# A change to a kernel

A Trainium2 kernel in raw Bass for eight cores. Each change is traced through the code before it is run; then its result is given, and at the end why.

## The inputs

From the reference program:

~~~python
kernel_name = 'mk_lm_tower_d1_tok_ids2048_r4_8c0732'
~~~

The reference program's inputs, by name, type and shape, before any split over the cores:

~~~text
x: int32 [8, 256]
L0_tok_emb: float32 [12500, 75]
L0_tok_W: float32 [75, 512]
L0_tok_b: float32 [512]
L0_attn_Wq: float32 [512, 512]
L0_attn_Wk: float32 [512, 512]
L0_attn_Wv: float32 [512, 512]
L0_attn_Wo: float32 [512, 512]
L0_attn_lambda_q1: float32 [16]
L0_attn_lambda_k1: float32 [16]
L0_attn_lambda_q2: float32 [16]
L0_attn_lambda_k2: float32 [16]
L0_attn_subln_weight: float32 [32]
L0_ffn_w13: float32 [2816, 512]
L0_ffn_w2: float32 [512, 1408]
L0_ffn_norm_w: float32 [1408]
~~~

## The kernel

This version passes the check below.

~~~python
import numpy as np
import concourse.bass as bass
from concourse import mybir
from concourse.alu_op_type import AluOpType as ALU
from contextlib import ExitStack
F32 = mybir.dt.float32
BF16 = mybir.dt.bfloat16
I32 = mybir.dt.int32
ACT = mybir.ActivationFunctionType
AX = mybir.AxisListType
CORES = 8
T, D, E = 256, 512, 75
E1 = E + 1
H, HD = 16, 16
VD = 2 * HD
F = 1408
P = 128
KD = D // P
KF = F // P
TT = T // P
HC = P // VD
NCH = H // HC
UNITS = TT * H
PAIRS = UNITS // 2
HH = H // 2
LAMBDA_INIT = 0.8 - 0.6 * float(np.exp(-0.3 * 12))
EPS = 1e-5
ROOT_D = float(np.sqrt(np.float32(D)))
ROUND = 1.5 * 2.0 ** 23
CHUNKS = [(0, 512), (512, 512), (1024, 384)]
NC = len(CHUNKS)
WARM_UPS = 20
HALF = D // 2
KEEP_UPS = 1
SLOTS = 6
IQ_HALVES = [(0, 6), (6, KF)]
W2_PIECES = [(0, 3), (3, 6), (6, 9), (9, KF)]
RSTD, AMAX, SCALE, INV, RMS, AMAX2, SCALE2, INV2, VAR, MS, MINUS = range(11)
def schedule():
    jobs = [("WU", 0), ("EC", 0), ("ET", 0), ("GW", (0, 0)), ("VT", 0), ("EM", 0), ("EM", 1), ("LN", 0), ("LN", 1), ("GW", (1, 0)), ("VS", 0),
            ("QK", 0), ("S", 0), ("LM", 0), ("QK", 1), ("LM", 1), ("GW", (0, 1)), ("GW", (1, 1))]
    early = {6: [("SQ", (0, 0))], 10: [("SQ", (0, 1))], 11: [("WO", (0, 0)), ("WO", (0, 1))], 14: [("SQ", (1, 0))]}
    middle = {
        6: [("MS", (0, 0))], 8: [("AT", (0, 0))], 10: [("MS", (0, 1))], 11: [("AT", (0, 1))], 12: [("L1", 0)], 13: [("L2", 0)], 14: [("MS", (1, 0))],
        15: [("AT", (1, 0))],
    }
    end = {
        0: [("GW", (2, 0)), ("GW", (2, 1)), ("V", 0), ("V", 1)], 1: [("QK", 2)], 3: [("QK", 3)],
        5: [("US", (0, 0))], 7: [("RB", (0, 0))],
        9: [("US", (0, 1))], 10: [("RB", (0, 1))], 11: [("WO", (0, 2)), ("WO", (0, 3))], 12: [("KU", 4)],
        13: [("KU", 6), ("US", (1, 0)), ("L3", 0)], 14: [("QT", 0), ("RB", (1, 0)), ("U1", (0, 0))], 15: [("U3", (0, 0)), ("G1", (0, 0))],
        16: [("U1", (0, 1))],
    }
    for t in range(PAIRS + 2):
        units = [u for u in (2 * t, 2 * t + 1) if u < UNITS]
        mixed = 1 <= t <= PAIRS
        if t + 1 < PAIRS:
            jobs += [("S", t + 1)]
        jobs += early.get(t, [])
        if units:
            jobs += [("MAX", t)]
        if mixed:
            jobs += [("RS", t - 1), ("RT", t - 1), ("MIX", t - 1)]
        jobs += [("EXP", u) for u in units]
        jobs += middle.get(t, [])
        if mixed:
            jobs += [("DT", t - 1)]
        if t >= 3 and t % 2 == 1:
            jobs += [("AV", t // 2 - 1)]
        jobs += end.get(t, [])
    jobs += [("US", (1, 1)), ("WO", (1, 0)), ("WO", (1, 1)), ("SQ", (1, 1)), ("MS", (1, 1)), ("G1", (0, 1)), ("U3", (0, 1)), ("RB", (1, 1)),
             ("AT", (1, 1)), ("G2", (0, 0)), ("G3", (0, 0)), ("WO", (1, 2)), ("WO", (1, 3)), ("L1", 1), ("U1", (0, 2)),
             ("L2", 1), ("L3", 1), ("GA", (0, 0)), ("G2", (0, 1)), ("G3", (0, 1)), ("G1", (0, 2)), ("U3", (0, 2)), ("QT", 1), ("GA", (0, 1)),
             ("G2", (0, 2)), ("G3", (0, 2)), ("U1", (1, 0)), ("GA", (0, 2)), ("U3", (1, 0)), ("I1", 0), ("I2", (0, 0)), ("I2", (0, 1)), ("G1", (1, 0)),
             ("G2", (1, 0)), ("G3", (1, 0)), ("U1", (1, 1)), ("IT", (0, 0)), ("U3", (1, 1)), ("IT", (0, 1)), ("GA", (1, 0)), ("G1", (1, 1)), ("G2", (1, 1)), ("G3", (1, 1)),
             ("U1", (1, 2)), ("U3", (1, 2)), ("GA", (1, 1)), ("G1", (1, 2)), ("DN", (0, 0)), ("DN", (0, 1)), ("G2", (1, 2)), ("G3", (1, 2)), ("GA", (1, 2)),
             ("I1", 1), ("I2", (1, 0)), ("I2", (1, 1)), ("IT", (1, 0)), ("IT", (1, 1)), ("Y", 0), ("DN", (1, 0)), ("DN", (1, 1)), ("Y", 1)]
    return jobs
SCHEDULE = schedule()
G_ORDER = [n for kind, n in SCHEDULE if kind == "GW"]
PE_KINDS = ("WU", "KU", "ET", "VT", "EM", "GW", "VS", "QK", "V", "S", "DT", "AV", "SQ", "RB", "WO", "QT", "U1", "U3", "IT", "DN")
FIXED_BANKS = {
    ("WU", 0): 0, ("ET", 0): 4, ("VT", 0): 6, ("EM", 0): 7, ("EM", 1): 5, ("VS", 0): 6, ("V", 0): 5, ("V", 1): 6,
    ("GW", (0, 0)): 0, ("GW", (1, 0)): 1, ("GW", (0, 1)): 7, ("GW", (1, 1)): 5, ("GW", (2, 0)): 7, ("GW", (2, 1)): 6,
    ("NORM", (0, 0)): 7, ("NORM", (0, 1)): 7, ("NORM", (1, 0)): 0, ("NORM", (1, 1)): 0,
    ("WO", 0): 7, ("WO", 1): 2, ("QT", 0): 7, ("QT", 1): 0,
    ("U1", (0, 0)): 1, ("U3", (0, 0)): 7, ("U1", (0, 1)): 3, ("U3", (0, 1)): 4, ("U1", (0, 2)): 5, ("U3", (0, 2)): 1,
    ("U1", (1, 0)): 3, ("U3", (1, 0)): 4, ("U1", (1, 1)): 5, ("U3", (1, 1)): 7, ("U1", (1, 2)): 1, ("U3", (1, 2)): 3,
    ("IT", (0, 0)): 0, ("IT", (0, 1)): 2, ("DN", 0): 6, ("IT", (1, 0)): 0, ("IT", (1, 1)): 2, ("DN", 1): 4,
}
BANK_OF_STAGE = {"SQ": "NORM", "MS": "NORM", "RB": "NORM", "AT": "NORM", "G1": "U1", "G2": "U3"}
def banks_of(kind, n):
    if kind in BANK_OF_STAGE:
        return [FIXED_BANKS[BANK_OF_STAGE[kind], n]]
    if kind == "S":
        return [2 * (n % 2), 2 * (n % 2) + 1]
    if kind in ("MAX", "EXP"):
        return [n % 4]
    if kind == "QK":
        return [(2, 3), (4, 6), (6, 7), (6, 7)][n]
    if kind == "DT":
        return [4]
    if kind == "KU":
        return [7]
    if kind == "AV":
        return [5 + n // 2 % 2]
    if kind in ("WO", "DN"):
        return [FIXED_BANKS[kind, n[0]]]
    return [FIXED_BANKS[kind, n]] if (kind, n) in FIXED_BANKS else []
def need(eng, sem, value):
    if value > 0:
        eng.wait_ge(sem, value)
class Steps:
    def __init__(self, eng, sem):
        self.eng, self.sem, self.done = eng, sem, 0
    def __call__(self, ins):
        self.done += 1
        ins.then_inc(self.sem, 1)
        self.eng.wait_ge(self.sem, self.done)
def build(nc, ids, emb, tok_w, tok_b, wq_t, wk_t, wv_t, wo_t, lams, subln, w13_t, w2_t, norm_w, out):
    with ExitStack() as ctx:
        def sb(name, shape, dt=F32):
            return ctx.enter_context(nc.sbuf_tensor(name, shape, dt))
        def sem(name):
            return ctx.enter_context(nc.semaphore(name))
        w13 = sb("w13", [P, KD, 2 * F])
        weights = sb("weights", [P, 3 * KD * D])
        wqkv = weights[:, :].rearrange("p (m k e) -> p m k e", m=3, k=KD)
        w2 = weights[:, D:D + KF * D].rearrange("p (k d) -> p k d", k=KF)
        wo = sb("wo", [P, KD, D])
        emb_w, emb_c, emb_ct = sb("emb_w", [E1, D]), sb("emb_c", [E1, D]), sb("emb_ct", [P, KD, E1])
        g = sb("g", [E1, 3, D])
        vecs, vec_t = sb("vecs", [P, TT, E1]), sb("vec_t", [E1, TT, P])
        vs, vs_t = sb("vs", [P, TT, E1]), sb("vs_t", [E1, TT, P])
        q_all, k_split, k_all = sb("q_all", [P, NCH, T]), sb("k_split", [P, NCH, 2, T]), sb("k_all", [P, T])
        probs, d_t = sb("probs", [P, SLOTS, 2, T]), sb("d_t", [P, 4, 2, TT, P])
        u_sq, a_t = sb("u_sq", [P, D]), sb("a_t", [P, KD, P])
        h, v = sb("h", [P, TT, D]), sb("v", [P, TT, D])
        xn, relu, gated = sb("xn", [P, TT, D]), sb("relu", [P, 2, 512]), sb("gated", [P, TT, F])
        q, q_t = sb("q", [P, D], BF16), sb("q_t", [P, TT, KD, P])
        iq, iq_t = sb("iq", [P, F], BF16), sb("iq_t", [P, TT, KF, P])
        norm_b = sb("norm_b", [P, F])
        ident, ident_b = sb("ident", [P, P]), sb("ident_b", [P, P], BF16)
        half_mask, head_mask = sb("half_mask", [P, 2]), sb("head_mask", [P, HC])
        idx = sb("idx", [P, TT], I32)
        stats, mv = sb("stats", [P, TT, 6]), sb("mv", [P, TT, 2])
        stats_e, mv_e = sb("stats_e", [E1, 6]), sb("mv_e", [E1, 2])
        var_eps, rstd = sb("var_eps", [P, TT]), sb("rstd", [P, TT])
        minus_half = sb("minus_half", [P, HH])
        neg_max, sums = sb("neg_max", [P, UNITS, 2]), sb("sums", [P, UNITS, 2])
        ratio = sb("ratio", [P, UNITS])
        ms, rms = sb("ms", [P, TT, H]), sb("rms", [P, TT, H])
        rms_wide = sb("rms_wide", [P, D // 2])
        col, sum_sq, amax_3 = sb("ffn_col", [P, TT, 11]), sb("sum_sq", [P, TT, NC]), sb("amax_3", [P, TT, NC])
        lam_in, lam_p = sb("lam_in", [P, 4, HD]), sb("lam_p", [P, 2, HD])
        lam_s, lam_e, neg_lam = sb("lam_s", [P, 2]), sb("lam_e", [P, 2]), sb("neg_lam", [P, 1])
        subln_col = sb("subln_col", [P, 1])
        scores = [ctx.enter_context(nc.psum_tensor(f"scores{n}", [P, 1024], F32)) for n in range(2)]
        bank = [scores[n // 2][:, n % 2 * 512:(n % 2 + 1) * 512] for n in range(4)]
        bank += [ctx.enter_context(nc.psum_tensor(f"bank{n}", [P, 512], F32)) for n in range(4, 8)]
        idx_in, gathered, emb_w_in = sem("idx_in"), [sem("gathered0"), sem("gathered1")], sem("emb_w_in")
        w_in = [[sem(f"w_in{m}{half}") for half in range(2)] for m in range(3)]
        wo_in = sem("wo_in")
        lam_in_ok, norm_in = sem("lam_in_ok"), sem("norm_in")
        w13_in, w2_in = [sem(f"w13_in{n}") for n in range(2 * NC)], [sem(f"w2_in{n}") for n in range(len(W2_PIECES))]
        ident_zero, ident_ok, ident_b_ok, ones_ok, half_ok = sem("ident_zero"), sem("ident_ok"), sem("ident_b_ok"), sem("ones_ok"), sem("half_ok")
        masks_ok = sem("masks_ok")
        lam_sums, lam_exp, subln_ok = sem("lam_sums"), sem("lam_exp"), sem("subln_ok")
        emb_c_ok, emb_turned, emb_ct_ok, g_done, g_ok = sem("emb_c_ok"), sem("emb_turned"), sem("emb_ct_ok"), sem("g_done"), sem("g_ok")
        vec_turned, vec_t_ok, emb_done, h_ok = sem("vec_turned"), sem("vec_t_ok"), sem("emb_done"), sem("h_ok")
        var_ok, rstd_ok, vs_ok, vs_turned, vs_t_ok = sem("var_ok"), sem("rstd_ok"), sem("vs_ok"), sem("vs_turned"), sem("vs_t_ok")
        q_done, k_done, q_all_ok, k_split_ok, k_all_ok = sem("q_done"), sem("k_done"), sem("q_all_ok"), sem("k_split_ok"), sem("k_all_ok")
        v_done, v_ok = sem("v_done"), sem("v_ok")
        scored, max_ok, exp_ok, mixed_ok = sem("scored"), sem("max_ok"), sem("exp_ok"), sem("mixed_ok")
        rs_ok, rt_ok = sem("rs_ok"), sem("rt_ok")
        d_turned, d_t_ok, av_done = sem("d_turned"), sem("d_t_ok"), sem("av_done")
        u_sq_ok, ssq_done, ms_ok, rms_ok, rms_turned, rms_wide_ok, a_t_ok, wo_done = (
            sem("u_sq_ok"), sem("ssq_done"), sem("ms_ok"), sem("rms_ok"), sem("rms_turned"), sem("rms_wide_ok"), sem("a_t_ok"), sem("wo_done"))
        mean_ok, centred_ok, scale_ok, rounded_ok = sem("mean_ok"), sem("centred_ok"), sem("scale_ok"), sem("rounded_ok")
        var2_ok, rstd2_ok, biased_ok, q_ok = sem("var2_ok"), sem("rstd2_ok"), sem("biased_ok"), sem("q_ok")
        q_turned, q_t_ok, x1_done, x3_done = sem("q_turned"), sem("q_t_ok"), sem("x1_done"), sem("x3_done")
        relu_ok, relu_sq_ok, gated_ok = sem("relu_ok"), sem("relu_sq_ok"), sem("gated_ok")
        sums_ok, inner_ok, ms2_ok, rms2_ok = sem("sums_ok"), sem("inner_ok"), sem("ms2_ok"), sem("rms2_ok")
        biased2_ok, iq_ok, iq_turned, iq_t_ok = sem("biased2_ok"), sem("iq_ok"), sem("iq_turned"), sem("iq_t_ok")
        down_done, y_ok, y_stored = sem("down_done"), sem("y_ok"), [sem("y_stored0"), sem("y_stored1")]
        dve_step = sem("dve_step")
        def w13_piece(w, n):
            c0, w_ = CHUNKS[n // 2]
            return w[:, :, (n % 2) * F + c0:(n % 2) * F + c0 + w_]
        block = ctx.enter_context(nc.Block())
        @block.sync
        def _(sp):
            sp.dma_start(idx[:, :], ids).then_inc(idx_in, 16)
            sp.dma_start(emb_w[0:E, :], tok_w).then_inc(emb_w_in, 16)
            sp.dma_start(emb_w[E:E1, :], tok_b).then_inc(emb_w_in, 16)
            def load_half(m, src, half):
                cols = slice(half * HALF, (half + 1) * HALF)
                sp.dma_start(wqkv[:, m, :, cols], src.rearrange("(k p) e -> p k e", p=P)[:, :, cols]).then_inc(w_in[m][half], 16)
            load_half(0, wq_t, 0)
            load_half(1, wk_t, 0)
            for i in range(TT):
                sp.wait_ge(gathered[i], 16)
            load_half(0, wq_t, 1)
            load_half(1, wk_t, 1)
            for n, lv in enumerate(lams):
                sp.dma_start(lam_in[:, n, :], lv.partition_broadcast(P)).then_inc(lam_in_ok, 16)
            for half in range(2):
                load_half(2, wv_t, half)
            for r in range(HC):
                sp.dma_start(subln_col[r * VD:(r + 1) * VD, :], subln).then_inc(lam_in_ok, 16)
            sp.dma_start(wo[:, :, :], wo_t.rearrange("(k p) e -> p k e", p=P)).then_inc(wo_in, 16)
            for n in range(2 * NC):
                sp.dma_start(w13_piece(w13, n), w13_piece(w13_t.rearrange("(k p) f -> p k f", p=P), n)).then_inc(w13_in[n], 16)
            sp.dma_start(norm_b[:, :], norm_w.partition_broadcast(P)).then_inc(norm_in, 16)
            sp.wait_ge(g_done, 6)
            for n, (k0, k1) in enumerate(W2_PIECES):
                sp.dma_start(w2[:, k0:k1, :], w2_t.rearrange("(k p) d -> p k d", p=P)[:, k0:k1, :]).then_inc(w2_in[n], 16)
            for i in range(TT):
                sp.wait_ge(y_ok, i + 1)
                sp.dma_start(out[i * P:(i + 1) * P, :], h[:, i, :]).then_inc(y_stored[i], 16)
            for i in range(TT):
                sp.wait_ge(y_stored[i], 16)
        @block.gpsimd
        def _(pool):
            pool.memset(ident[:, :], 0.0).then_inc(ident_zero, 1)
            pool.wait_ge(ident_zero, 1)
            pool.affine_select(out=ident[:, :], in_=ident[:, :], compare_op=ALU.not_equal, fill=1.0,
                               base=0, pattern=[[-1, P]], channel_multiplier=1).then_inc(ident_ok, 1)
            pool.wait_ge(ones_ok, 1)
            pool.wait_ge(idx_in, 16)
            for i in range(TT):
                pool.indirect_dma_start(out=vecs[:, i, 0:E], out_offset=None, in_=emb,
                                        in_offset=bass.IndirectOffsetOnAxis(ap=idx[:, i:i + 1], axis=0)).then_inc(gathered[i], 16)
            pool.wait_ge(ident_ok, 1)
            pool.tensor_copy(ident_b[:, :], ident[:, :]).then_inc(ident_b_ok, 1)
            pool.wait_ge(half_ok, 1)
            def rsqrt(dst, src, n, ready, level, done):
                pool.wait_ge(ready, level)
                pool.tensor_tensor(dst, src, minus_half[:, 0:n], ALU.pow).then_inc(done, 1)
            for kind, n in SCHEDULE:
                if kind == "LN":
                    rsqrt(rstd[:, n:n + 1], var_eps[:, n:n + 1], 1, var_ok, n + 1, rstd_ok)
                elif kind == "MS":
                    i, half = n
                    heads = slice(half * HH, (half + 1) * HH)
                    rsqrt(rms[:, i, heads], ms[:, i, heads], HH, ms_ok, 2 * i + half + 1, rms_ok)
                elif kind == "QK" and n >= 2:
                    pool.wait_ge(masks_ok, 2)
                    pool.wait_ge(k_all_ok, n - 1)
                    for a in range(2):
                        pool.tensor_scalar(k_split[:, n, a, :], k_all[:, :], half_mask[:, a:a + 1], None, ALU.mult).then_inc(k_split_ok, 1)
                elif kind == "L1":
                    rsqrt(col[:, n, RSTD:RSTD + 1], col[:, n, VAR:VAR + 1], 1, var2_ok, n + 1, rstd2_ok)
                elif kind == "I1":
                    rsqrt(col[:, n, RMS:RMS + 1], col[:, n, MS:MS + 1], 1, ms2_ok, n + 1, rms2_ok)
                elif kind == "G3" and n != (1, NC - 1):
                    i, c = n
                    c0, w = CHUNKS[c]
                    if n == (0, 0):
                        pool.wait_ge(norm_in, 16)
                    pool.wait_ge(sums_ok, NC * i + c + 1)
                    pool.tensor_tensor(gated[:, i, c0:c0 + w], gated[:, i, c0:c0 + w], norm_b[:, c0:c0 + w], ALU.mult).then_inc(inner_ok, 1)
        @block.scalar
        def _(act):
            activation = nc.scalar.activation
            for kind, n in SCHEDULE:
                b = [bank[k] for k in banks_of(kind, n)]
                if kind == "ET":
                    act.wait_ge(emb_turned, 1)
                    activation(emb_ct[:, :, :], b[0][:, 0:KD * E1].rearrange("p (k e) -> p k e", k=KD), ACT.Copy).then_inc(emb_ct_ok, 1)
                elif kind == "VT":
                    act.wait_ge(vec_turned, 1)
                    activation(vec_t[:, :, :], b[0][0:E1, 0:T].rearrange("p (i t) -> p i t", i=TT), ACT.Copy).then_inc(vec_t_ok, 1)
                elif kind == "GW":
                    m, half = n
                    act.wait_ge(g_done, G_ORDER.index(n) + 1)
                    activation(g[:, m, half * HALF:(half + 1) * HALF], b[0][0:E1, 0:HALF], ACT.Copy,
                               scale=ROOT_D * (HD ** -0.5 if m == 0 else 1.0)).then_inc(g_ok, 1)
                elif kind == "VS":
                    act.wait_ge(vs_turned, 1)
                    activation(vs_t[:, :, :], b[0][0:E1, 0:T].rearrange("p (i t) -> p i t", i=TT), ACT.Copy).then_inc(vs_t_ok, 1)
                    for i in range(TT):
                        act.wait_ge(var_ok, i + 1)
                        activation(h[:, i, :], bank[FIXED_BANKS["EM", i]][:, :], ACT.Copy, scale=ROOT_D).then_inc(h_ok, 1)
                elif kind == "QK":
                    act.wait_ge(q_done, n + 1)
                    activation(q_all[:, n, :], b[0][:, 0:T], ACT.Copy).then_inc(q_all_ok, 1)
                elif kind == "V":
                    act.wait_ge(v_done, n + 1)
                    activation(v[:, n, :], b[0][:, :], ACT.Copy).then_inc(v_ok, 1)
                elif kind == "LM" and n == 1:
                    act.wait_ge(lam_sums, 1)
                    activation(lam_e[:, :], lam_s[:, :], ACT.Exp).then_inc(lam_exp, 1)
                elif kind == "EXP":
                    act.wait_ge(max_ok, n // 2 + 1)
                    need(act, d_turned, (n - SLOTS) // 2 + 1)
                    for a in range(2):
                        activation(probs[:, n % SLOTS, a, :], b[0][:, a * T:(a + 1) * T], ACT.Exp, bias=neg_max[:, n, a:a + 1],
                                   accum_out=sums[:, n, a:a + 1]).then_inc(exp_ok, 1)
                elif kind == "DT":
                    act.wait_ge(d_turned, n + 1)
                    need(act, av_done, n // 2 - 1)
                    activation(d_t[:, n % 4, :, :, :], b[0][:, :].rearrange("p (u j t) -> p u j t", u=2, j=TT), ACT.Copy).then_inc(d_t_ok, 1)
                elif kind == "US":
                    i, half = n
                    cols = slice(half * T, (half + 1) * T)
                    act.wait_ge(av_done, NCH * i + NCH // 2 * (half + 1))
                    need(act, ssq_done, 2 * (i - 1) + half + 1)
                    activation(u_sq[:, cols], bank[5 + half][:, 0:T], ACT.Square).then_inc(u_sq_ok, 1)
                elif kind == "RB":
                    i, half = n
                    act.wait_ge(rms_turned, 2 * i + half + 1)
                    need(act, a_t_ok, 2 * i + half)
                    act.wait_ge(subln_ok, 1)
                    activation(rms_wide[:, :], b[0][:, 0:T], ACT.Copy, scale=subln_col[:, 0:1]).then_inc(rms_wide_ok, 1)
                elif kind == "L1":
                    act.wait_ge(mean_ok, n + 1)
                    activation(xn[:, n, :], h[:, n, :], ACT.Identity, bias=col[:, n, MINUS:MINUS + 1]).then_inc(centred_ok, 1)
                elif kind == "L3":
                    act.wait_ge(scale_ok, n + 1)
                    activation(xn[:, n, :], xn[:, n, :], ACT.Copy, scale=col[:, n, SCALE:SCALE + 1], bias=ROUND).then_inc(rounded_ok, 1)
                    act.wait_ge(biased_ok, n + 1)
                    need(act, q_turned, n)
                    activation(q[:, :], xn[:, n, :], ACT.Copy, bias=-ROUND).then_inc(q_ok, 1)
                elif kind == "QT":
                    act.wait_ge(q_turned, n + 1)
                    activation(q_t[:, n, :, :], b[0][:, :].bitcast(BF16)[:, 0:D].rearrange("p (k t) -> p k t", k=KD), ACT.Copy).then_inc(q_t_ok, 1)
                elif kind == "G1":
                    i, c = n
                    c0, w = CHUNKS[c]
                    k = NC * i + c
                    act.wait_ge(x1_done, k + 1)
                    gate = relu[:, k % 2, 0:w]
                    need(act, sums_ok, k - 1)
                    activation(gate, b[0][:, 0:w], ACT.Relu, scale=col[:, i, INV:INV + 1]).then_inc(relu_ok, 1)
                    act.wait_ge(relu_ok, k + 1)
                    activation(gate, gate, ACT.Square).then_inc(relu_sq_ok, 1)
                elif kind == "G3":
                    i, c = n
                    c0, w = CHUNKS[c]
                    k = NC * i + c
                    act.wait_ge(gated_ok, k + 1)
                    activation(relu[:, k % 2, 0:w], gated[:, i, c0:c0 + w], ACT.Square, accum_out=sum_sq[:, i, c:c + 1]).then_inc(sums_ok, 1)
                elif kind == "I2":
                    i, half = n
                    k0, k1 = IQ_HALVES[half]
                    act.wait_ge(biased2_ok, 2 * i + half + 1)
                    need(act, iq_turned, 2 * (i - 1) + half + 1)
                    activation(iq[:, k0 * P:k1 * P], gated[:, i, k0 * P:k1 * P], ACT.Copy, bias=-ROUND).then_inc(iq_ok, 1)
                elif kind == "IT":
                    i, half = n
                    k0, k1 = IQ_HALVES[half]
                    act.wait_ge(iq_turned, 2 * i + half + 1)
                    activation(iq_t[:, i, k0:k1, :], b[0][:, :].bitcast(BF16)[:, 0:(k1 - k0) * P].rearrange("p (k t) -> p k t", t=P),
                               ACT.Copy).then_inc(iq_t_ok, 1)
        @block.vector
        def _(dve):
            vec = nc.vector
            step = Steps(dve, dve_step)
            vec.memset(vecs[:, :, :], 1.0).then_inc(ones_ok, 1)
            vec.memset(minus_half[:, :], -0.5).then_inc(half_ok, 1)
            dve.wait_ge(ident_ok, 1)
            vec.tensor_reduce(half_mask[:, :], ident[:, :].rearrange("p (b a s) -> p a b s", b=HC, a=2), AX.XY, ALU.add).then_inc(masks_ok, 1)
            vec.tensor_reduce(head_mask[:, :], ident[:, :].rearrange("p (b e) -> p b e", b=HC), AX.X, ALU.add).then_inc(masks_ok, 1)
            def c_(i, k):
                return col[:, i, k:k + 1]
            for kind, n in SCHEDULE:
                b = [bank[k] for k in banks_of(kind, n)]
                if kind == "EC":
                    dve.wait_ge(emb_w_in, 32)
                    step(vec.bn_stats(stats_e[:, :], emb_w[:, :]))
                    step(vec.bn_aggr(mv_e[:, :], stats_e[:, :]))
                    vec.tensor_scalar(emb_c[:, :], emb_w[:, :], mv_e[:, 0:1], None, ALU.subtract).then_inc(emb_c_ok, 1)
                elif kind == "LN":
                    dve.wait_ge(emb_done, n + 1)
                    step(vec.bn_stats(stats[:, n, :], bank[FIXED_BANKS["EM", n]][:, :]))
                    step(vec.bn_aggr(mv[:, n, :], stats[:, n, :]))
                    vec.tensor_scalar(var_eps[:, n:n + 1], mv[:, n, 1:2], float(D), EPS, ALU.mult, ALU.add).then_inc(var_ok, 1)
                elif kind == "VS":
                    for i in range(TT):
                        dve.wait_ge(rstd_ok, i + 1)
                        vec.tensor_scalar(vs[:, i, :], vecs[:, i, :], rstd[:, i:i + 1], None, ALU.mult).then_inc(vs_ok, 1)
                elif kind == "QK":
                    dve.wait_ge(masks_ok, 2)
                    dve.wait_ge(k_done, n + 1)
                    if n < 2:
                        for a in range(2):
                            vec.tensor_scalar(k_split[:, n, a, :], b[1][:, 0:T], half_mask[:, a:a + 1], None, ALU.mult).then_inc(k_split_ok, 1)
                    else:
                        need(dve, k_split_ok, 2 * n if n > 2 else 0)
                        vec.tensor_copy(k_all[:, :], b[1][:, 0:T]).then_inc(k_all_ok, 1)
                elif kind == "LM" and n == 0:
                    dve.wait_ge(lam_in_ok, 16 * (len(lams) + HC))
                    step(vec.tensor_tensor(lam_p[:, :, :], lam_in[:, 0:4:2, :], lam_in[:, 1:4:2, :], ALU.mult))
                    vec.tensor_reduce(lam_s[:, :], lam_p[:, :, :], AX.X, ALU.add).then_inc(lam_sums, 1)
                    vec.tensor_scalar(subln_col[:, :], subln_col[:, :], 1.0 - LAMBDA_INIT, None, ALU.mult).then_inc(subln_ok, 1)
                elif kind == "LM":
                    dve.wait_ge(lam_exp, 1)
                    step(vec.tensor_tensor(neg_lam[:, :], lam_e[:, 1:2], lam_e[:, 0:1], ALU.subtract))
                    step(vec.tensor_scalar(neg_lam[:, :], neg_lam[:, :], -LAMBDA_INIT, None, ALU.add))
                elif kind == "MAX":
                    dve.wait_ge(scored, n + 1)
                    vec.tensor_reduce(neg_max[:, 2 * n:2 * n + 2, :].rearrange("p u a -> p (u a)"), scores[n % 2][:, :].rearrange("p (a t) -> p a t", a=4),
                                      AX.X, ALU.max, negate=True).then_inc(max_ok, 1)
                elif kind == "RS":
                    dve.wait_ge(exp_ok, 4 * (n + 1))
                    us = slice(2 * n, 2 * n + 2)
                    vec.reciprocal(ratio[:, us], sums[:, us, 1]).then_inc(rs_ok, 1)
                elif kind == "RT":
                    dve.wait_ge(rs_ok, n + 1)
                    us = slice(2 * n, 2 * n + 2)
                    vec.scalar_tensor_tensor(out=ratio[:, us], in0=sums[:, us, 0], scalar=neg_lam[:, 0:1], in1=ratio[:, us],
                                             op0=ALU.mult, op1=ALU.mult).then_inc(rt_ok, 1)
                elif kind == "MIX":
                    dve.wait_ge(rt_ok, n + 1)
                    for u in (2 * n, 2 * n + 1):
                        p1, p2 = probs[:, u % SLOTS, 0, :], probs[:, u % SLOTS, 1, :]
                        vec.scalar_tensor_tensor(out=p1, in0=p2, scalar=ratio[:, u:u + 1], in1=p1,
                                                 op0=ALU.mult, op1=ALU.add).then_inc(mixed_ok, 1)
                elif kind == "MS":
                    i, half = n
                    heads, us = slice(half * HH, (half + 1) * HH), slice(i * H + half * HH, i * H + (half + 1) * HH)
                    step(vec.scalar_tensor_tensor(out=ms[:, i, heads], in0=sums[:, us, 0], scalar=EPS, in1=sums[:, us, 0], op0=ALU.mult, op1=ALU.mult))
                    dve.wait_ge(ssq_done, 2 * i + half + 1)
                    vec.scalar_tensor_tensor(out=ms[:, i, heads], in0=b[0][:, T:T + HH], scalar=1.0 / VD, in1=ms[:, i, heads],
                                             op0=ALU.mult, op1=ALU.add).then_inc(ms_ok, 1)
                elif kind == "AT":
                    i, half = n
                    dve.wait_ge(rms_wide_ok, 2 * i + half + 1)
                    need(dve, wo_done, i)
                    vec.tensor_tensor(a_t[:, 2 * half:2 * half + 2, :].rearrange("p k t -> p (k t)"), bank[5 + half][:, 0:T], rms_wide[:, :],
                                      ALU.mult).then_inc(a_t_ok, 1)
                elif kind == "L1":
                    dve.wait_ge(wo_done, n + 1)
                    dve.wait_ge(h_ok, n + 1)
                    step(vec.tensor_tensor(h[:, n, :], bank[FIXED_BANKS["WO", n]][:, :], h[:, n, :], ALU.add))
                    step(vec.bn_stats(stats[:, n, :], h[:, n, :]))
                    step(vec.bn_aggr(mv[:, n, :], stats[:, n, :]))
                    vec.tensor_scalar(c_(n, MINUS), mv[:, n, 0:1], -1.0, None, ALU.mult).then_inc(mean_ok, 1)
                    vec.tensor_scalar(c_(n, VAR), mv[:, n, 1:2], EPS, None, ALU.add).then_inc(var2_ok, 1)
                elif kind == "L2":
                    dve.wait_ge(centred_ok, n + 1)
                    step(vec.tensor_reduce(c_(n, AMAX), xn[:, n, :], AX.X, ALU.max, apply_absolute_value=True))
                    dve.wait_ge(rstd2_ok, n + 1)
                    step(vec.tensor_scalar(c_(n, AMAX), c_(n, AMAX), c_(n, RSTD), 1e-5, ALU.mult, ALU.max))
                    step(vec.reciprocal(c_(n, SCALE), c_(n, AMAX)))
                    vec.tensor_scalar(c_(n, SCALE), c_(n, SCALE), 127.0, c_(n, RSTD), ALU.mult, ALU.mult).then_inc(scale_ok, 1)
                    vec.tensor_scalar(c_(n, INV), c_(n, AMAX), 1.0 / 127.0, None, ALU.mult)
                elif kind == "L3":
                    dve.wait_ge(rounded_ok, n + 1)
                    vec.tensor_scalar(xn[:, n, :], xn[:, n, :], ROUND + 127.0, ROUND - 128.0, ALU.min, ALU.max).then_inc(biased_ok, 1)
                elif kind == "G2":
                    i, c = n
                    c0, w = CHUNKS[c]
                    k = NC * i + c
                    dve.wait_ge(x3_done, k + 1)
                    dve.wait_ge(relu_sq_ok, k + 1)
                    vec.scalar_tensor_tensor(out=gated[:, i, c0:c0 + w], in0=b[0][:, 0:w], scalar=c_(i, INV), in1=relu[:, k % 2, 0:w],
                                             op0=ALU.mult, op1=ALU.mult).then_inc(gated_ok, 1)
                elif kind == "G3" and n == (1, NC - 1):
                    i, c = n
                    c0, w = CHUNKS[c]
                    dve.wait_ge(sums_ok, NC * i + c + 1)
                    step(vec.tensor_tensor(gated[:, i, c0:c0 + w], gated[:, i, c0:c0 + w], norm_b[:, c0:c0 + w], ALU.mult))
                elif kind == "GA":
                    i, c = n
                    c0, w = CHUNKS[c]
                    if n != (1, NC - 1):
                        dve.wait_ge(inner_ok, NC * i + c + 1)
                    step(vec.tensor_reduce(amax_3[:, i, c:c + 1], gated[:, i, c0:c0 + w], AX.X, ALU.max, apply_absolute_value=True))
                elif kind == "I1":
                    dve.wait_ge(sums_ok, NC * (n + 1))
                    step(vec.tensor_reduce(c_(n, MS), sum_sq[:, n, :], AX.X, ALU.add))
                    vec.tensor_scalar(c_(n, MS), c_(n, MS), 1.0 / F, EPS, ALU.mult, ALU.add).then_inc(ms2_ok, 1)
                    step(vec.tensor_reduce(c_(n, AMAX2), amax_3[:, n, :], AX.X, ALU.max))
                    dve.wait_ge(rms2_ok, n + 1)
                    step(vec.tensor_scalar(c_(n, AMAX2), c_(n, AMAX2), c_(n, RMS), 1e-5, ALU.mult, ALU.max))
                    step(vec.reciprocal(c_(n, SCALE2), c_(n, AMAX2)))
                    vec.tensor_scalar(c_(n, INV2), c_(n, AMAX2), 1.0 / 127.0, None, ALU.mult)
                    step(vec.tensor_scalar(c_(n, SCALE2), c_(n, SCALE2), 127.0, c_(n, RMS), ALU.mult, ALU.mult))
                elif kind == "I2":
                    i, half = n
                    k0, k1 = IQ_HALVES[half]
                    part = gated[:, i, k0 * P:k1 * P]
                    step(vec.tensor_scalar(part, part, c_(i, SCALE2), 127.0, ALU.mult, ALU.min))
                    vec.tensor_scalar(part, part, -128.0, ROUND, ALU.max, ALU.add).then_inc(biased2_ok, 1)
                elif kind == "Y":
                    dve.wait_ge(down_done, n + 1)
                    vec.scalar_tensor_tensor(out=h[:, n, :], in0=bank[FIXED_BANKS["DN", n]][:, :], scalar=c_(n, INV2), in1=h[:, n, :],
                                             op0=ALU.mult, op1=ALU.add).then_inc(y_ok, 1)
        @block.tensor
        def _(pe):
            matmul, transpose = nc.tensor.matmul, nc.tensor.transpose
            ident_high = ident[:, :].bitcast(BF16).rearrange("p (d x) -> p d x", x=2)[:, :, 1]
            wq_high = weights[:, 0:D].bitcast(BF16).rearrange("p (d x) -> p d x", x=2)[:, :, 1]
            def freed(kind, n):
                return {"ET": lambda: (emb_ct_ok, 1), "VT": lambda: (vec_t_ok, 1), "EM": lambda: (h_ok, n + 1), "GW": lambda: (g_ok, G_ORDER.index(n) + 1),
                        "VS": lambda: (vs_t_ok, 1), "V": lambda: (v_ok, n + 1), "S": lambda: (exp_ok, 4 * (n + 1)),
                        "DT": lambda: (d_t_ok, n + 1), "AV": lambda: (a_t_ok, n // 2 + 1), "NORM": lambda: (rms_wide_ok, 2 * n[0] + n[1] + 1),
                        "WO": lambda: (var2_ok, n[0] + 1), "QT": lambda: (q_t_ok, n + 1), "U1": lambda: (relu_ok, NC * n[0] + n[1] + 1),
                        "U3": lambda: (gated_ok, NC * n[0] + n[1] + 1), "IT": lambda: (iq_t_ok, 2 * n[0] + n[1] + 1),
                        "DN": lambda: (y_ok, n[0] + 1)}[kind]()
            holder = {}
            for kind, n in SCHEDULE:
                if kind not in PE_KINDS:
                    continue
                b = [bank[k] for k in banks_of(kind, n)]
                stage = {"SQ": "NORM", "RB": "NORM"}.get(kind, kind)
                for a, k in enumerate(banks_of(kind, n)):
                    held = holder.get(k)
                    same_sum = held and stage == held[0] and (kind == "AV" and n // 2 == held[1] // 2 or kind == "RB" and n == held[1]
                                                              or kind in ("WO", "DN") and n[0] == held[1][0])
                    if held and held[0] == "QK":
                        if held[2] == 0:
                            pe.wait_ge(q_all_ok, held[1] + 1)
                        else:
                            pe.wait_ge(*((k_split_ok, 2 * (held[1] + 1)) if held[1] < 2 else (k_all_ok, held[1] - 1)))
                    elif held and held[0] not in ("WU", "KU") and not same_sum:
                        pe.wait_ge(*freed(*held[:2]))
                    holder[k] = (stage, n, a)
                if kind == "KU":
                    for _ in range(n):
                        matmul(b[0][:, :], wq_high[:, 0:P], wq_high, start=True, stop=True)
                elif kind == "WU":
                    pe.wait_ge(ident_ok, 1)
                    for _ in range(WARM_UPS):
                        matmul(b[0][:, 0:2 * P], ident_high, ident[:, :].bitcast(BF16), start=True, stop=True)
                elif kind == "ET":
                    pe.wait_ge(emb_c_ok, 1)
                    for k in range(KD):
                        last = transpose(b[0][:, k * E1:(k + 1) * E1], emb_c[:, k * P:(k + 1) * P], ident[0:E1, 0:E1])
                    last.then_inc(emb_turned, 1)
                elif kind == "VT":
                    for i in range(TT):
                        pe.wait_ge(gathered[i], 16)
                        last = transpose(b[0][0:E1, i * P:(i + 1) * P], vecs[:, i, :], ident[:, :])
                    last.then_inc(vec_turned, 1)
                elif kind == "EM":
                    pe.wait_ge(vec_t_ok, 1)
                    pe.wait_ge(emb_w_in, 32)
                    matmul(b[0][:, :], vec_t[:, n, :], emb_w[:, :], start=True, stop=True).then_inc(emb_done, 1)
                elif kind == "GW":
                    m, half = n
                    pe.wait_ge(emb_ct_ok, 1)
                    pe.wait_ge(w_in[m][half], 16)
                    for k in range(KD):
                        last = matmul(b[0][0:E1, 0:HALF], emb_ct[:, k, :], wqkv[:, m, k, half * HALF:(half + 1) * HALF], start=(k == 0), stop=(k == KD - 1))
                    last.then_inc(g_done, 1)
                elif kind == "VS":
                    for i in range(TT):
                        pe.wait_ge(vs_ok, i + 1)
                        last = transpose(b[0][0:E1, i * P:(i + 1) * P], vs[:, i, :], ident[:, :])
                    last.then_inc(vs_turned, 1)
                elif kind == "QK":
                    pe.wait_ge(vs_t_ok, 1)
                    pe.wait_ge(g_ok, G_ORDER.index((1, n // 2)) + 1)
                    vs_all = vs_t[:, :, :].rearrange("p i t -> p (i t)")
                    matmul(b[1][:, 0:T], g[:, 1, n * P:(n + 1) * P], vs_all, start=True, stop=True).then_inc(k_done, 1)
                    matmul(b[0][:, 0:T], g[:, 0, n * P:(n + 1) * P], vs_all, start=True, stop=True).then_inc(q_done, 1)
                elif kind == "V":
                    pe.wait_ge(g_ok, 6)
                    matmul(b[0][:, :], vs_t[:, n, :], g[:, 2, :], start=True, stop=True).then_inc(v_done, 1)
                elif kind == "S":
                    i, m = divmod(n, HH)
                    c = 2 * m // HC
                    pe.wait_ge(q_all_ok, c + 1)
                    pe.wait_ge(k_split_ok, 2 * (c + 1))
                    for _ in range(KEEP_UPS if n > 0 else 0):
                        matmul(b[0][:, :], wq_high[:, 0:P], wq_high, start=True, stop=True)
                    for s in range(2):
                        rows = slice((2 * m + s) % HC * VD, ((2 * m + s) % HC + 1) * VD)
                        last = matmul(b[s][:, :], q_all[rows, c, i * P:(i + 1) * P], k_split[rows, c, :, :].rearrange("p a t -> p (a t)"),
                                      start=True, stop=True)
                    last.then_inc(scored, 1)
                elif kind == "DT":
                    for s in range(2):
                        u = 2 * n + s
                        pe.wait_ge(mixed_ok, u + 1)
                        for j in range(TT):
                            last = transpose(b[0][:, (s * TT + j) * P:(s * TT + j + 1) * P], probs[:, u % SLOTS, 0, j * P:(j + 1) * P], ident[:, :])
                    last.then_inc(d_turned, 1)
                elif kind == "AV":
                    pe.wait_ge(d_t_ok, 2 * (n + 1))
                    pe.wait_ge(v_ok, TT)
                    c = n % NCH
                    for j in range(TT):
                        for r in range(HC):
                            hd, rows = HC * c + r, slice(r * VD, (r + 1) * VD)
                            last = matmul(b[0][rows, c % 2 * P:(c % 2 + 1) * P], v[:, j, hd * VD:(hd + 1) * VD], d_t[:, (2 * n + r // 2) % 4, r % 2, j, :],
                                          start=(j == 0), stop=(j == TT - 1))
                    last.then_inc(av_done, 1)
                elif kind == "SQ":
                    i, half = n
                    pe.wait_ge(u_sq_ok, 2 * i + half + 1)
                    pe.wait_ge(masks_ok, 2)
                    for k in range(2):
                        c0 = half * T + k * P
                        last = matmul(b[0][:, T + k * HC:T + (k + 1) * HC], u_sq[:, c0:c0 + P], head_mask[:, :], start=True, stop=True)
                    last.then_inc(ssq_done, 1)
                elif kind == "RB":
                    i, half = n
                    pe.wait_ge(rms_ok, 2 * i + half + 1)
                    for k in range(2):
                        for r in range(HC):
                            hd = half * HH + k * HC + r
                            last = matmul(b[0][r * VD:(r + 1) * VD, k * P:(k + 1) * P], rms[:, i, hd:hd + 1].to_broadcast([P, VD]), ident[:, :],
                                          start=True, stop=True)
                    last.then_inc(rms_turned, 1)
                elif kind == "WO":
                    i, k = n
                    pe.wait_ge(a_t_ok, 2 * i + k // 2 + 1)
                    pe.wait_ge(wo_in, 16)
                    last = matmul(b[0][:, :], a_t[:, k, :], wo[:, k, :], start=(k == 0), stop=(k == KD - 1))
                    if k == KD - 1:
                        last.then_inc(wo_done, 1)
                elif kind == "QT":
                    pe.wait_ge(q_ok, n + 1)
                    pe.wait_ge(ident_b_ok, 1)
                    turned = b[0][:, :].bitcast(BF16)
                    for k in range(KD):
                        last = transpose(turned[:, k * P:(k + 1) * P], q[:, k * P:(k + 1) * P], ident_b[:, :])
                    last.then_inc(q_turned, 1)
                elif kind in ("U1", "U3"):
                    i, c = n
                    part, done = (0, x1_done) if kind == "U1" else (1, x3_done)
                    c0, w = CHUNKS[c]
                    pe.wait_ge(q_t_ok, i + 1)
                    pe.wait_ge(w13_in[2 * c + part], 16)
                    cols = slice(part * F + c0, part * F + c0 + w)
                    for k in range(KD):
                        last = matmul(b[0][:, 0:w], q_t[:, i, k, :], w13[:, k, cols], start=(k == 0), stop=(k == KD - 1))
                    last.then_inc(done, 1)
                elif kind == "IT":
                    i, half = n
                    k0, k1 = IQ_HALVES[half]
                    pe.wait_ge(iq_ok, 2 * i + half + 1)
                    turned = b[0][:, :].bitcast(BF16)
                    for k in range(k0, k1):
                        last = transpose(turned[:, (k - k0) * P:(k - k0 + 1) * P], iq[:, k * P:(k + 1) * P], ident_b[:, :])
                    last.then_inc(iq_turned, 1)
                elif kind == "DN":
                    i, half = n
                    pe.wait_ge(iq_t_ok, 2 * i + half + 1)
                    for k in range(*IQ_HALVES[half]):
                        pe.wait_ge(w2_in[[k < e for _, e in W2_PIECES].index(True)], 16)
                        last = matmul(b[0][:, :], iq_t[:, i, k, :], w2[:, k, :], start=(k == 0), stop=(k == KF - 1))
                    if half == 1:
                        last.then_inc(down_done, 1)
def kernel(**inputs):
    import concourse.bacc as bacc
    from concourse.bass_utils import run_bass_kernel_spmd
    a = {k: np.asarray(v) for k, v in inputs.items()}
    t = lambda w: np.ascontiguousarray(w.T)
    arrays = {
        "emb": a["L0_tok_emb"], "tok_w": a["L0_tok_W"], "tok_b": a["L0_tok_b"].reshape(1, D),
        "wq_t": t(a["L0_attn_Wq"]), "wk_t": t(a["L0_attn_Wk"]), "wv_t": t(a["L0_attn_Wv"]), "wo_t": t(a["L0_attn_Wo"]),
        "lq1": a["L0_attn_lambda_q1"], "lk1": a["L0_attn_lambda_k1"],
        "lq2": a["L0_attn_lambda_q2"], "lk2": a["L0_attn_lambda_k2"],
        "subln": a["L0_attn_subln_weight"].reshape(VD, 1),
        "w13_t": t(a["L0_ffn_w13"]), "w2_t": t(a["L0_ffn_w2"]), "norm_w": a["L0_ffn_norm_w"],
    }
    arrays = {k: np.ascontiguousarray(v) for k, v in arrays.items()}
    of_core = [dict(arrays, ids=t(a["x"][core].reshape(TT, P))) for core in range(CORES)]
    nc = bacc.Bacc("TRN2", target_bir_lowering=False, num_devices=1)
    d = {k: nc.dram_tensor(k, v.shape, mybir.dt.from_np(v.dtype), kind="ExternalInput").ap() for k, v in of_core[0].items()}
    out = nc.dram_tensor("h_out", (T, D), F32, kind="ExternalOutput").ap()
    build(nc, d["ids"], d["emb"], d["tok_w"], d["tok_b"], d["wq_t"], d["wk_t"], d["wv_t"], d["wo_t"],
          [d["lq1"], d["lk1"], d["lq2"], d["lk2"]], d["subln"], d["w13_t"], d["w2_t"], d["norm_w"], out)
    r = run_bass_kernel_spmd(nc, of_core, core_ids=list(range(CORES)))
    return np.stack([r.results[core]["h_out"] for core in range(CORES)])
~~~

## The check

Each version is built for the chip and then run in the instruction-level simulator with its race detector on. The run must end, and the outputs must be finite and agree with the reference within bounds. A version can fail by a data race, a semaphore race, a deadlock, NaN or inf, wrong values, a read of memory that it has not written, or a refusal by the build. The simulator fills memory that was never written with NaN and refuses most reads of bytes that still belong to an earlier tile.

## Change 1, to the kernel above

~~~diff
--- before.py
+++ after.py
@@ -38,14 +38,14 @@
 RSTD, AMAX, SCALE, INV, RMS, AMAX2, SCALE2, INV2, VAR, MS, MINUS = range(11)
 def schedule():
     jobs = [("WU", 0), ("EC", 0), ("ET", 0), ("GW", (0, 0)), ("VT", 0), ("EM", 0), ("EM", 1), ("LN", 0), ("LN", 1), ("GW", (1, 0)), ("VS", 0),
-            ("QK", 0), ("S", 0), ("LM", 0), ("QK", 1), ("LM", 1), ("GW", (0, 1)), ("GW", (1, 1))]
+            ("QK", 0), ("QE", 0), ("S", 0), ("LM", 0), ("LM", 1)]
     early = {6: [("SQ", (0, 0))], 10: [("SQ", (0, 1))], 11: [("WO", (0, 0)), ("WO", (0, 1))], 14: [("SQ", (1, 0))]}
     middle = {
-        6: [("MS", (0, 0))], 8: [("AT", (0, 0))], 10: [("MS", (0, 1))], 11: [("AT", (0, 1))], 12: [("L1", 0)], 13: [("L2", 0)], 14: [("MS", (1, 0))],
+        2: [("QE", 2)], 3: [("QE", 3)], 6: [("MS", (0, 0))], 8: [("AT", (0, 0))], 10: [("MS", (0, 1))], 11: [("AT", (0, 1))], 12: [("L1", 0)], 13: [("L2", 0)], 14: [("MS", (1, 0))],
         15: [("AT", (1, 0))],
     }
     end = {
-        0: [("GW", (2, 0)), ("GW", (2, 1)), ("V", 0), ("V", 1)], 1: [("QK", 2)], 3: [("QK", 3)],
+        0: [("QK", 1), ("QE", 1), ("GW", (0, 1)), ("GW", (1, 1))], 1: [("QK", 2), ("GW", (2, 0)), ("GW", (2, 1))], 2: [("QK", 3), ("V", 0)],
         5: [("US", (0, 0))], 7: [("RB", (0, 0))],
         9: [("US", (0, 1))], 10: [("RB", (0, 1))], 11: [("WO", (0, 2)), ("WO", (0, 3))], 12: [("KU", 4)],
         13: [("KU", 6), ("US", (1, 0)), ("L3", 0)], 14: [("QT", 0), ("RB", (1, 0)), ("U1", (0, 0))], 15: [("U3", (0, 0)), ("G1", (0, 0))],
@@ -65,6 +65,8 @@
         jobs += middle.get(t, [])
         if mixed:
             jobs += [("DT", t - 1)]
+        if t == 3:
+            jobs += [("V", 1)]
         if t >= 3 and t % 2 == 1:
             jobs += [("AV", t // 2 - 1)]
         jobs += end.get(t, [])
@@ -81,7 +83,7 @@
 PE_KINDS = ("WU", "KU", "ET", "VT", "EM", "GW", "VS", "QK", "V", "S", "DT", "AV", "SQ", "RB", "WO", "QT", "U1", "U3", "IT", "DN")
 FIXED_BANKS = {
     ("WU", 0): 0, ("ET", 0): 4, ("VT", 0): 6, ("EM", 0): 7, ("EM", 1): 5, ("VS", 0): 6, ("V", 0): 5, ("V", 1): 6,
-    ("GW", (0, 0)): 0, ("GW", (1, 0)): 1, ("GW", (0, 1)): 7, ("GW", (1, 1)): 5, ("GW", (2, 0)): 7, ("GW", (2, 1)): 6,
+    ("GW", (0, 0)): 0, ("GW", (1, 0)): 1, ("GW", (0, 1)): 7, ("GW", (1, 1)): 5, ("GW", (2, 0)): 5, ("GW", (2, 1)): 5,
     ("NORM", (0, 0)): 7, ("NORM", (0, 1)): 7, ("NORM", (1, 0)): 0, ("NORM", (1, 1)): 0,
     ("WO", 0): 7, ("WO", 1): 2, ("QT", 0): 7, ("QT", 1): 0,
     ("U1", (0, 0)): 1, ("U3", (0, 0)): 7, ("U1", (0, 1)): 3, ("U3", (0, 1)): 4, ("U1", (0, 2)): 5, ("U3", (0, 2)): 1,
@@ -96,7 +98,7 @@
         return [2 * (n % 2), 2 * (n % 2) + 1]
     if kind in ("MAX", "EXP"):
         return [n % 4]
-    if kind == "QK":
+    if kind in ("QK", "QE"):
         return [(2, 3), (4, 6), (6, 7), (6, 7)][n]
     if kind == "DT":
         return [4]
@@ -244,7 +246,7 @@
                     i, half = n
                     heads = slice(half * HH, (half + 1) * HH)
                     rsqrt(rms[:, i, heads], ms[:, i, heads], HH, ms_ok, 2 * i + half + 1, rms_ok)
-                elif kind == "QK" and n >= 2:
+                elif kind == "QE" and n >= 2:
                     pool.wait_ge(masks_ok, 2)
                     pool.wait_ge(k_all_ok, n - 1)
                     for a in range(2):
@@ -282,7 +284,7 @@
                     for i in range(TT):
                         act.wait_ge(var_ok, i + 1)
                         activation(h[:, i, :], bank[FIXED_BANKS["EM", i]][:, :], ACT.Copy, scale=ROOT_D).then_inc(h_ok, 1)
-                elif kind == "QK":
+                elif kind == "QE":
                     act.wait_ge(q_done, n + 1)
                     activation(q_all[:, n, :], b[0][:, 0:T], ACT.Copy).then_inc(q_all_ok, 1)
                 elif kind == "V":
@@ -380,7 +382,7 @@
                     for i in range(TT):
                         dve.wait_ge(rstd_ok, i + 1)
                         vec.tensor_scalar(vs[:, i, :], vecs[:, i, :], rstd[:, i:i + 1], None, ALU.mult).then_inc(vs_ok, 1)
-                elif kind == "QK":
+                elif kind == "QE":
                     dve.wait_ge(masks_ok, 2)
                     dve.wait_ge(k_done, n + 1)
                     if n < 2:
@@ -565,7 +567,7 @@
                     c = 2 * m // HC
                     pe.wait_ge(q_all_ok, c + 1)
                     pe.wait_ge(k_split_ok, 2 * (c + 1))
-                    for _ in range(KEEP_UPS if n > 0 else 0):
+                    for _ in range(KEEP_UPS if n > 1 else 0):
                         matmul(b[0][:, :], wq_high[:, 0:P], wq_high, start=True, stop=True)
                     for s in range(2):
                         rows = slice((2 * m + s) % HC * VD, ((2 * m + s) % HC + 1) * VD)
~~~

### Trace

1. The hunks, in order.
- Head list: QK 1, GW (0,1), GW (1,1) leave the head; ("QE", 0) is added after QK 0.
- `middle`: QE 2 at t=2, QE 3 at t=3.
- `end`: t=0 holds QK 1, QE 1, GW (0,1), GW (1,1); t=1 holds QK 2, GW (2,0), GW (2,1); t=2 holds QK 3, V 0.
- Loop: V 1 after DT at t=3, before AV 0.
- Banks: GW (2,0) 7→5, GW (2,1) 6→5.
- `banks_of`: QE shares QK's banks.
- Pool, Activation and Vector handle QE instead of QK; PE keeps QK.
- Keep-up matmuls start at n > 1.

2. New order around the change: head ... GW(1,0), VS, QK0, QE0, S0, LM0, LM1.
- t=0: S1, MAX0, EXP0, EXP1, QK1, QE1, GW(0,1), GW(1,1).
- t=1: S2, MAX1, RS0, RT0, MIX0, EXP2, EXP3, DT0, QK2, GW(2,0), GW(2,1).
- t=2: S3, MAX2, RS1, RT1, MIX1, EXP4, EXP5, QE2, DT1, QK3, V0.
- t=3: S4, MAX3, RS2, RT2, MIX2, EXP6, EXP7, QE3, DT2, V1, AV0.
- t=4: S5, MAX4, ..., DT3. At t=5: S6, ..., DT4, AV1.

3. G_ORDER comes from SCHEDULE: (0,0), (1,0), (0,1), (1,1), (2,0), (2,1). It is unchanged. `sp.wait_ge(g_done, 6)` keeps its meaning. QK1 waits `G_ORDER.index((1, n // 2)) + 1` = index (1,0)+1 = 2. QK2 and QK3 wait g_ok 4, which covers (0,1) and (1,1).

4. Data needs of S. Pair n has i, m = divmod(n, 8) and c = 2m//4. S0 and S1 need c=0; S2, S3 c=1; S4, S5 c=2; S6, S7 c=3.
S2 waits q_all_ok 2 and k_split_ok 4, from QE1 at the end of t=0. S4 waits q_all_ok 3 and k_split_ok 6, from QE2 at t=2. S6 waits 4 and 8, from QE3 at t=3. PE meets S4 after QK3 and V0, and QK2 is earlier than QE2's wait. S8 onward, at i=1, needs lower chunks already present.

5. PE bank walk, head. Bank 0: WU, GW(0,0), S0. Bank 1: GW(1,0), S0. Bank 4: ET. Bank 6: VT, VS. Bank 7: EM0. Bank 5: EM1. QK0 takes banks 2 (q) and 3 (k).
S0 on 0, 1: GW(0,0) freed by g_ok 1 and GW(1,0) by g_ok 2. S1 on 2, 3: QK holds; bank 2 waits q_all_ok 1, bank 3 waits k_split_ok 2. Both come from QE0, ahead of LM0 on Vector.

6. QK1 on banks 4, 6. Bank 4: ET freed by emb_ct_ok. Bank 6: VS freed by vs_t_ok. GW(0,1) on bank 7: EM0 freed by h_ok 1. GW(1,1) on bank 5: EM1 freed by h_ok 2. h_ok is raised by Activation in VS. LN's reads of EM by Vector end before var_ok, which Activation awaited before the h copy. The waits cover both readers.

7. Does GW(0,1) on PE need anything of Activation that sits behind it? Activation order at t=0: EXP0, EXP1, QE1, GW(0,1), GW(1,1). EXP0 waits max_ok 1, Vector's MAX0, which waits scored 1. PE issued S0 and S1 before QK1. S1 waits on QE0 only. LM1 on Activation waits lam_sums from LM0, whose Vector inputs are DMA loads and which comes after QE0. This closes.

8. t=1 on PE: S2 on banks 0, 1, held by S0: exp_ok 4, from EXP0 and EXP1. Then DT0 on bank 4, held by (QK,1,0): q_all_ok 2. DT0 waits mixed_ok 1 and 2. MIX0 needs RT0, which needs neg_lam from LM1, stepped. QK2 on 6 (q), 7 (k): bank 6 held by (QK,1,1): k_split_ok 4, and bank 7 held by GW(0,1): g_ok 3. PE waits g_ok 4 here, served after QE1 on Activation. GW(2,0) on bank 5: GW(1,1), g_ok 4. GW(2,1) on bank 5: held by GW(2,0), stage GW, with `same_sum` only for AV, RB, WO, DN; it waits g_ok 5. Activation at t=1: EXP2, EXP3, DT0, GW(2,0), GW(2,1). It copies GW(2,0) on g_done 5, which PE has issued before its wait. This closes.

9. t=2 on PE: S3 on banks 2, 3 held by S1: exp_ok 8, from EXP2 and EXP3. S3 then waits q_all_ok 2. DT1 on bank 4 held by DT0: d_t_ok 1. DT1 waits mixed_ok 4.
QK3 on 6, 7: bank 6 held by (QK,2,0) waits q_all_ok 3; bank 7 held by (QK,2,1) waits k_all_ok 2-1 = 1. Both come from QE2, in Activation and Vector order before DT1. Activation's QE2 follows EXP5, which waits max_ok 3, MAX2 on scored 3. S2 was issued at t=1. EXP4 needs d_turned (4-6)//2+1 = 0, no wait; EXP5 the same. Closed.
V0 on bank 5 held by GW(2,1): g_ok 6. The matmul also waits g_ok 6.

10. Could Vector stall at t=2? Vector order: MAX2, RS1, RT1, MIX1, QE2. RS1 waits exp_ok 8. QE2 on Vector: k_done 3, then for n=2 `need(..., 0)`, and the copy to k_all. k_done 3 comes from QK2, whose PE waits are g_ok 4, k_split_ok 4. QE1's Vector part supplies k_split_ok 4. Closed.

11. t=3 on PE: S4 on 0, 1 held by S2: exp_ok 12, EXP4 and EXP5. It waits q_all_ok 3 and k_split_ok 6, the Pool's product after k_all_ok 1. Vector MAX3 on scored 4. DT2 on bank 4: d_t_ok 2.
Activation at t=3: EXP6 needs d_turned 1, EXP7 d_turned (1//2)+1 = 1, DT0, earlier. Then QE3: q_done 4 from QK3. PE order places QK3 before S4. Vector QE3: k_done 4, `need(dve, k_split_ok, 6)`, then the copy. Pool at QE2 raises k_split_ok to 6 with no dependence on QE3.
V1 on bank 6 held by (QK,3,0): q_all_ok 4, from QE3, before DT2 on Activation. PE waits it after DT2, and DT2 waits mixed_ok 6 from MIX2, ahead of QE3 on Vector. Closed.

12. AV0 on bank 5+0 = 5 held by V0: v_ok 1. It waits d_t_ok 2 and v_ok TT = 2. Who writes v? Activation's V jobs: V0 at the end of t=2, V1 after DT2 at t=3. Activation V0 waits v_done 1; V1 waits v_done 2. v_ok 2 arrives. AV0 on Activation is nothing. The (v_done, n+1) order V0, V1 is kept.
AV1 at t=5 is on bank 5 + (1//2 % 2) = 5, same sum. AV2 at t=7 goes to bank 6 held by V1: v_ok 2.

13. The later bank 7 users: holder is now (QK,3,1) as before; GW(2,0) no longer uses it. SQ(0,0) at t=6 on bank 7 waits k_all_ok 3-1 = 2, from QE3. GW(2,1) no longer holds bank 6 before V1.

14. Semaphore kinds: k_split_ok gets 2 from QE0 and 2 from QE1, Vector, then 2 each from Pool. Could Pool's come before Vector's? Pool waits k_all_ok, raised by Vector QE2 after QE1's instructions on a FIFO queue. PE's QK2 itself waited k_split_ok 4 on bank 6, and k_done 3 follows. The order is carried by semaphores: Vector QE2 waits k_done 3. q_all_ok increments are all Activation's.
For a value of 2 at S0 only QE0's two increments can supply it: QE1's follow k_done 2, and QK1 comes on PE after S0's wait. g_ok: 1..6 in order from Activation.

15. Pool's order. QE2 sits at `middle` t=2, QE3 at t=3, both after LN and before MS(0,0) at t=6. MS ready order holds. QE3 on Pool waits k_all_ok 2.
k_all reuse: Vector's copy at QE3 waits k_split_ok 6, so Pool's reads have ended.

16. d_t and probs. d_t slot n%4 with DT4 `need(av_done, 1)`: AV0 at t=3 precedes DT4 at t=5. DT3 at t=4 needs 0. At EXP8 in t=4, d_turned 2; DT1 issued at t=2. EXP10 in t=5 needs d_turned 3, DT2. PE at t=4 issues S5 on banks 2, 3: exp_ok 16, EXP6 and EXP7. None depends on a later job.

17. Keep-ups. S2 and later issue a matmul on bank b[0] from `wq_high`, the high halves of weights[:, 0:D], which is wqkv m=0, k=0, all 512 columns. With n > 0 and the old order, GW(0,1) had waited w_in[0][1] before S1. Now S1 precedes GW(0,1), and the guard `n > 1` removes S1's keep-up. S2 comes after GW(0,1) and GW(1,1) on PE, so `pe.wait_ge(w_in[m][half], 16)` has passed for both halves of m=0. S2's bank 0 wait is made before the keep-up. The w2 load begins at column D, so wq_high is never overwritten.

18. Operation of w2 over weights: w2 starts at column D and needs g_done 6, raised after the last read of wqkv m=1, 2. GW matmuls complete in order on PE. This is unaffected.

19. Bank conflicts by readers. EXP and S pairs keep banks 0-3. QE1 reads bank 4 on Activation and bank 6 on Vector, different banks. QE0 reads 2 and 3. QE2 and QE3 read 6 on Activation, 7 on Vector. GW(0,1) writes bank 7 while QE1 reads 4, 6. GW(2,x) writes 5 while nothing reads 5 but the ordered copy. MAX and EXP are ordered by max_ok. V0 writes 5 while QE3 reads 6, 7.
QK2's writes to bank 6 follow k_split_ok 4, and bank 4's Activation read ends before DT0. QK3's k matmul on 7 follows k_all_ok 1.

20. Does any engine still use QK for evacuation? `holder` stage "QK" stays on PE, and QE is not in PE_KINDS. Activation's list of `b` for QE is (q, k), so b[0] and b[1] are right. For kinds with n a tuple, `banks_of` is unchanged. The dict of `freed` has V, so V0 and V1 resolve.

21. Forecast. Every wait resolves to an earlier job, and every new bank holder is released by its last reader. The riskiest access is `wq_high` in the keep-up before the second half of Wq has landed; it is closed by `KEEP_UPS if n > 1` together with GW(0,1)'s wait on `w_in[0][1]` ahead of S2. A pass is expected.

Verdict before the run: it passes the check (chance of passing: 93 in 100).

### Result

The version passed the check. It also gave the right result on a Trainium2 chip.

## Why change 1 passed

A near version failed with a data race:

~~~text
RaceCondition: Single-core race (core 0)
READ(weights) without proper synchronization with prior op WRITE(weights) that updates w_in01 to 16, but this READ only waited on w_in01 >= 0. The prior op is SDMA packets on HWDGE queue of SP (qSPDynamicHW) engines 0,1,2,3,4,5,6,7,8,9,10,11,12,13,14,15 (#5 on engine 0).
Prior Instruction I-59 :  SP DMACopy wait:S[gathered1]>=16 out=[dt.float32@weights_set+256:[[6144, 128], [512, 4], [1, 256]]] in=[dt.float32@wq_t_set+256:[[512, 128], [65536, 4], [1, 256]]] queue=qSPDynamicHW mode=Copy oob_is_err=True cce_op=AluOpType.bypass single_packet=False ant_dge_precooked=True  update:S[w_in01]+=16
[cut]
~~~

From that version to this one:

~~~diff
--- before.py
+++ after.py
@@ -568,5 +568,5 @@
                     pe.wait_ge(q_all_ok, c + 1)
                     pe.wait_ge(k_split_ok, 2 * (c + 1))
-                    for _ in range(KEEP_UPS if n > 0 else 0):
+                    for _ in range(KEEP_UPS if n > 1 else 0):
                         matmul(b[0][:, :], wq_high[:, 0:P], wq_high, start=True, stop=True)
                     for s in range(2):
~~~

The place most likely to break is the keep-up matmul in `S`. It reads `wq_high`, which is `weights[:, 0:D]`: all 512 columns of Wq's first k block, so both halves loaded by `load_half(0, wq_t, 0)` and `load_half(0, wq_t, 1)`. The second load signals `w_in[0][1]`, and the only PE wait on it is in `GW (0, 1)`: `pe.wait_ge(w_in[m][half], 16)`.

Before the change, `GW (0, 1)` stood in the head list, ahead of `("S", 1)`, so `n > 0` was enough. The change moves it to `end[0]`, behind `("S", 1)` but ahead of `("S", 2)`. `KEEP_UPS if n > 1 else 0` removes the one keep-up that would now run too early; from S 2 on, the wait has been passed.

The near version differs only in `n > 0`. Its message names a write of `weights` at offset 256 that raises `w_in01` to 16, and a read that "only waited on w_in01 >= 0". The reading instruction is not printed, but the one line that differs removes only S 1's keep-up matmul and the race goes with it, so that matmul is the read. The rule comes from the message and the code. The Trainium skill's DMA page ("DMA: Bandwidth & Descriptors") agrees: data is known to have landed only once the full completion count has arrived.

The trace in hindsight. The forecast was right. Step 17 decided it: it found that S 1 now precedes `GW (0, 1)` and that the guard drops S 1's keep-up; step 21 named this as the riskiest access, and the near version's race confirms it. 
 
Step 14's "QK1 comes on PE after S0's wait" holds. The pass settles, for the simulator and the chip run reported, the doubts over bank reuse and stalls in steps 5 to 13.

To carry over. When matmuls or other jobs are moved past each other in a static schedule, check every dummy or keep-up read too: list the bytes it reads and confirm that the DMA wait it borrowed from a moved job still comes first on that engine.
